# A change to a kernel

A Trainium2 kernel in raw Bass. Each change is traced through the code before it is run; then its result is given, and at the end why.

## The inputs

From the reference program:

~~~python
kernel_name = 'mk_decoder_preln_d2_seqx_r4_d52c7d'
~~~

The reference program's inputs, by name, type and shape:

~~~text
x: float32 [2, 1024, 256]
ctx_1024: float32 [2, 64, 256]
L0_attn_Wq: float32 [256, 1024]
L0_attn_Wkv: float32 [256, 2048]
L0_attn_Wo: float32 [1024, 256]
L0_attn_bo: float32 [256]
L0_attn_rel_emb: float32 [32, 16]
L0_xattn_Wq: float32 [256, 512]
L0_xattn_Wk: float32 [256, 512]
L0_xattn_Wv: float32 [256, 512]
L0_xattn_Wo: float32 [512, 256]
L0_xattn_bo: float32 [256]
L0_ffn_norm_weight: float32 [256]
L0_ffn_gate_weight: bfloat16 [8, 256]
L0_ffn_gate_bias: bfloat16 [8]
L0_ffn_mlp1_weight: bfloat16 [8, 512, 256]
L0_ffn_mlp1_bias: bfloat16 [8, 512]
L0_ffn_mlp2_weight: bfloat16 [8, 256, 256]
L0_ffn_mlp2_bias: bfloat16 [8, 256]
L1_attn_la_wqs: float32 [16, 256, 64]
L1_attn_la_wks: float32 [16, 256, 64]
L1_attn_la_wvs: float32 [16, 256, 64]
L1_attn_la_pw: float32 [1024, 256]
L1_attn_la_pb: float32 [256]
L1_attn_la_g: float32 [256]
L1_attn_la_b: float32 [256]
L1_attn_lf_w1: float32 [256, 1024]
L1_attn_lf_b1: float32 [1024]
L1_attn_lf_w2: float32 [1024, 256]
L1_attn_lf_b2: float32 [256]
L1_attn_lf_g: float32 [256]
L1_attn_lf_b: float32 [256]
L1_attn_sa_wqs: float32 [16, 256, 64]
L1_attn_sa_wks: float32 [16, 256, 64]
L1_attn_sa_wvs: float32 [16, 256, 64]
L1_attn_sa_pw: float32 [1024, 256]
L1_attn_sa_pb: float32 [256]
L1_attn_sa_g: float32 [256]
L1_attn_sa_b: float32 [256]
L1_attn_pf_w1: float32 [256, 1024]
L1_attn_pf_b1: float32 [1024]
L1_attn_pf_w2: float32 [1024, 256]
L1_attn_pf_b2: float32 [256]
L1_attn_pf_g: float32 [256]
L1_attn_pf_b: float32 [256]
L1_xattn_W_qa: float32 [8, 256, 256]
L1_xattn_b_qa: float32 [8, 256]
L1_xattn_W_ka: float32 [8, 256, 256]
L1_xattn_b_ka: float32 [8, 256]
L1_xattn_W_va: float32 [8, 256, 256]
L1_xattn_b_va: float32 [8, 256]
L1_xattn_W_qt: float32 [8, 256, 256]
L1_xattn_b_qt: float32 [8, 256]
L1_xattn_W_kt: float32 [8, 256, 256]
L1_xattn_b_kt: float32 [8, 256]
L1_xattn_W_vt: float32 [8, 256, 256]
L1_xattn_b_vt: float32 [8, 256]
L1_xattn_W_o: float32 [8, 256, 256]
L1_xattn_b_o: float32 [8, 256]
L1_xattn_W_ffn: float32 [8, 256, 256]
L1_xattn_b_ffn: float32 [8, 256]
L1_xattn_gamma: float32 [8, 256]
L1_xattn_beta: float32 [8, 256]
L1_xattn_gating_factor: float32 [8]
L1_ffn_Wg: float32 [256, 8]
L1_ffn_A: float32 [8, 256, 16]
L1_ffn_B: float32 [8, 16, 256]
~~~

## The kernel

This version passes the check below. Parts that the changes do not touch are left out, as marked.

~~~python
import math
from contextlib import ExitStack, contextmanager
import numpy as np
import concourse.bass as bass
from concourse import mybir
F32 = mybir.dt.float32
F32R = mybir.dt.float32r
BF16 = mybir.dt.bfloat16
ALU = mybir.AluOpType
ACT = mybir.ActivationFunctionType
AX = mybir.AxisListType
P = 128
D = 256
KC = D // P
B, T = 2, 1024
# ... lines 16 to 20 left out
CP = PT * P
# ... lines 22 to 24 left out
H0, DH = 16, 64
# ... lines 26 to 31 left out
SEG = 32
FF = 1024
EH, EHD = 8, 32
# ... lines 35 to 49 left out
class Banks:
    def __init__(self, sig, banks, units):
        self.sig, self.banks, self.units = sig, banks, units
        self.at = {u: i for i, u in enumerate(units)}
    def __call__(self, stage, n):
        return self.banks[self.at[stage, n] % len(self.banks)]
    def take(self, pe, stage, n):
        i = self.at[stage, n]
# ... lines 58 to 69 left out
def turn(nc, sig):
    with nc.Block() as block:
        yield block
    sig.clear()
def spread(ap, n):
    return ap.unsqueeze(2).broadcast_to([ap.shape[0], ap.shape[1], n])
def over_tiles(ap, n):
    return ap.unsqueeze(1).broadcast_to([ap.shape[0], n, ap.shape[1]])
def norm_buffers(sb, name, tiles=PT):
    return sb(f"{name}_st", [P, tiles, 6]), sb(f"{name}_mv", [P, tiles, 2]), sb(f"{name}_rs", [P, tiles])
def norm_stats(v, sig, ln, s, x, buffers):
    st, mv, _ = buffers
# ... lines 82 to 91 left out
    _, mv, rs = buffers
# ... lines 93 to 99 left out
def norm_apply(v, sig, ln, s, x, out, buffers):
    _, mv, rs = buffers
    v.wait_ge(sig(f"{ln}_rstd"), s + 1)
    for t in range(rs.shape[1]):
        v.tensor_scalar(out[:, t, :], x[:, t, :], mv[:, t, 0:1], rs[:, t:t + 1],
                        ALU.subtract, ALU.mult).then_inc(sig(f"{ln}_h"), 1)
# ... lines 106 to 109 left out
def part_columns(pe, sig, banks, stage, n, rows, ident, dt=F32):
    bank = banks.take(pe, stage, n)
    if dt != F32:
        bank = bank.bitcast(dt)
    for k in range(KC):
        for t in range(PT):
            last = pe.transpose(bank[:, (k * PT + t) * P:(k * PT + t + 1) * P], rows[:, t, k * P:(k + 1) * P], ident[:, :])
# ... lines 117 to 119 left out
        bank = banks.take(pe, stage, s * (count // 2) + u)
# ... lines 121 to 126 left out
def part_rows(pe, sig, banks, stage, n, cols, weight, pieces, width=D):
    bank = banks.take(pe, stage, n)
# ... lines 129 to 138 left out
        bank = banks.take(pe, stage, s * (count // 2) + u)
# ... lines 140 to 147 left out
    bank = banks.take(pe, stage, n)
# ... lines 149 to 153 left out
def top_two(v, sig, name, chain, logits, rev, w):
# ... lines 155 to 158 left out
    chain(v.tensor_tensor(eq[:, :, :], eq[:, :, :], revb, ALU.mult))
    chain(v.tensor_reduce(mark[:, :], eq[:, :, :], AX.X, ALU.max))
    chain(v.tensor_tensor(one[:, :, :], revb, spread(mark[:, :], E0), ALU.is_equal))
    chain(v.scalar_tensor_tensor(rest[:, :, :], one[:, :, :], -HUGE, logits[:, :, :], ALU.mult, ALU.add))
# ... lines 163 to 165 left out
def top_two_weights(v, sig, name, chain, rev, w, combine, s, made=False):
# ... lines 167 to 169 left out
    chain(v.tensor_tensor(eq[:, :, :], eq[:, :, :], revb, ALU.mult))
# ... lines 171 to 174 left out
    if not made:
        chain(v.tensor_scalar(first, w["e"][:, :], 1.0, None, ALU.add))
        chain(v.reciprocal(first, first))
        chain(v.tensor_tensor(second, first, w["e"][:, :], ALU.mult))
    chain(v.tensor_tensor(one[:, :, :], one[:, :, :], spread(first, E0), ALU.mult))
    chain(v.tensor_tensor(two[:, :, :], two[:, :, :], spread(second, E0), ALU.mult))
# ... lines 181 to 194 left out
def prepare(nc, A, S, K, psum, hT, raw, W):
    ident, identb, mhalf = K["ident"], K["identb"], K["mhalf"]
    with ExitStack() as ctx:
        sig = Signals(nc, ctx, "s")
        def sb(name, shape, dt=F32):
            return ctx.enter_context(nc.sbuf_tensor(f"s_{name}", shape, dt))
# ... lines 201 to 217 left out
        with nc.Block() as block:
            @block.sync
            def _(sp):
                for c in range(NCH):
                    sp.dma_start(x[:, c, :, :], A["x_rev"][c * CH:(c + 1) * CH, :].rearrange("(t p) d -> p t d", p=P)).then_inc(sig(f"ld_x{c}"), 16)
                sp.wait_ge(sig("table_out"), 4)
                sp.dma_start(S["table"][:, :], table[:, :]).then_inc(sig("st"), 16)
                sp.wait_ge(sig("zeroed"), 3)
                for wn in range(B * WIN):
                    sp.dma_start(S["vb"][wn, :, :], zero[:, :]).then_inc(sig("st_zero"), 16)
                sp.wait_ge(sig("st_zero"), 16 * B * WIN)
                sp.wait_ge(sig("bv_out"), 1)
                for hd in range(XH):
                    dst = S["vb"].rearrange("w (h k) n -> h w k n", h=XH)[hd, :, :, hd * DH:(hd + 1) * DH]
                    sp.dma_start(dst, vrow[:, hd * DH:(hd + 1) * DH]).then_inc(sig("st"), 16)
                sp.wait_ge(sig("kb_out"), 2)
                sp.dma_start(S["kb"].rearrange("w p n -> p w n"),
                             kb[:, :, :, :].rearrange("p w h k -> p w (h k)")).then_inc(sig("st"), 16)
                sp.wait_ge(sig("ek_out"), 2 * 4)
                sp.dma_start(S["ek"].rearrange("b p n -> p b n"),
                             ek[:, :, :, :, :].rearrange("p b s m k -> p b (s m k)")).then_inc(sig("st"), 16)
                sp.wait_ge(sig("ev_out"), 1)
                sp.dma_start(S["ev"].rearrange("b p n -> p b n"), ev[:, :, :]).then_inc(sig("st"), 16)
                sp.wait_ge(sig("st"), 16 * (1 + XH + 3))
            @block.gpsimd
            def _(g):
                def rstd(c):
                    norm_rstd(g, sig, f"n{c}", 0, norms[c], mhalf)
                g.memset(mhalf[:, :], -0.5).then_inc(sig("half"), 1)
                g.wait_ge(sig("half"), 1)
                rstd(0)
                g.memset(kb[:, :, :, :], 0.0).then_inc(sig("zeroed"), 1)
                rstd(1)
                g.wait_ge(sig("ld_b"), 16 * 4)
                for b in range(B):
                    g.tensor_tensor(hc[:, :, b * NKEY:(b + 1) * NKEY], ctxT[:, :, b * NKEY:(b + 1) * NKEY],
                                    pe_[:, :, :], ALU.add).then_inc(sig("hc"), 1)
                rstd(2)
                g.memset(ek[:, :, :, :, :], 0.0).then_inc(sig("zeroed"), 1)
                rstd(3)
                g.memset(zero[:, :], 0.0).then_inc(sig("zeroed"), 1)
            @block.scalar
            def _(a):
                for dst, src in ((emb[:, :], A["rel_emb"]), (hot[:, :], A["hot"])):
                    a.dma_start(dst, src).then_inc(sig("ld_table"), 16)
                for name in ("ident", "eye", "rev"):
                    a.dma_start(K[name][:, :], A[name]).then_inc(sig("ld_k"), 16)
                for dst, src in ((ctxT[:, :, :], A["ctxT"]), (pe_[:, :, :], A["posT"]),
                                 (wk[:, :, :], A["b_wk"]), (wv[:, :, :], A["b_wv"])):
                    a.dma_start(dst, src).then_inc(sig("ld_b"), 16)
                for dst, src in ((we[:, :, :, :], A["e_wk"]), (be[:, :, :], A["e_bk"]), (wev[:, :, :, :], A["e_wv"]),
                                 (bev[:, :], A["e_bv"]), (cs[:, :, :], A["e_kcs"]), (gate[:, :], A["e_gate"])):
                    a.dma_start(dst, src).then_inc(sig("ld_e"), 16)
                a.dma_start(raw[:, :, :].rearrange("p k n -> p (k n)"), A["a_wqkv"][0, :, :]).then_inc(sig("ld_raw"), 16)
                for c in range(4):
                    a.wait_ge(sig("table_ps"), c + 1)
                    a.activation(table[:, c * 512:(c + 1) * 512], psum[0:H0, c, :], ACT.Copy).then_inc(sig("table_out"), 1)
                a.wait_ge(sig("ld_e"), 16 * 6)
                a.activation(gate[:, :], gate[:, :], ACT.Sigmoid).then_inc(sig("gate"), 1)
                a.wait_ge(sig("zeroed"), 3)
                a.wait_ge(sig("bk_ps"), 1)
                for hd in range(2):
                    for hp in range(4):
                        keys = psum[hd * DH:(hd + 1) * DH, 4, hp * P:(hp + 1) * P].rearrange("p (w k) -> p w k", k=WK)
                        last = a.activation(kb[hd * DH:(hd + 1) * DH, :, hp, hd * WK:(hd + 1) * WK], keys, ACT.Copy)
                    last.then_inc(sig("kb_out"), 1)
                a.wait_ge(sig("ld_raw"), 16)
                a.activation(W[:, 0, :, :], raw[:, :, :], ACT.Copy).then_inc(sig("w_hi"), 1)
                for u, (c, k) in enumerate(units):
                    a.wait_ge(sig("hT_ps"), u + 1)
                    a.activation(hT[0][:, k, c * CH:(c + 1) * CH], psum[:, empty[u][0], :], ACT.Copy).then_inc(sig("hT_hi"), 1)
            @block.tensor
            def _(pe):
# ... lines 291 to 321 left out
                for u, (c, k) in enumerate(units):
# ... lines 323 to 325 left out
                    for t in range(NT):
                        last = pe.transpose(psum[:, bank, t * P:(t + 1) * P], h[:, c, t, k * P:(k + 1) * P], ident[:, :])
                    last.then_inc(sig("hT_ps"), 1)
            @block.vector
            def _(v):
# ... lines 331 to 338 left out
                v.tensor_copy(identb[:, :], ident[:, :])
# ... lines 340 to 343 left out
                chain(v.tensor_scalar(gate[:, :], gate[:, :], EHD ** -0.5, None, ALU.mult))
                for s in range(2):
                    v.wait_ge(sig("ek_ps"), s + 1)
                    for m in range(KC):
                        i = 2 * s + m
                        for sw, dst in ((0, t1), (1, t2)):
                            chain(v.scalar_tensor_tensor(dst[:, i, :], psum[:, 6 + s, (sw * KC + m) * P:(sw * KC + m + 1) * P],
                                                         be[:, 2 * s + sw, m:m + 1], cs[:, sw, :], ALU.add, ALU.mult))
                        chain(v.tensor_tensor(t1[:, i, :], t1[:, i, :], t2[:, i, :], ALU.add))
                        chain(v.tensor_scalar(t1[:, i, :], t1[:, i, :], gate[:, 0:1] if s else EHD ** -0.5, None, ALU.mult))
                    for hd in range(4):
                        rows = slice(hd * EHD, (hd + 1) * EHD)
                        for b in range(B):
                            last = v.tensor_copy(ek[rows, b, s, :, hd * NKEY:(hd + 1) * NKEY],
                                                 t1[rows, 2 * s:2 * s + 2, b * NKEY:(b + 1) * NKEY])
# ... lines 359 to 369 left out
def self_attention(nc, A, S, K, psum):
    ident = K["ident"]
    with ExitStack() as ctx:
        def sb(name, shape, dt=F32):
            return ctx.enter_context(nc.sbuf_tensor(f"a_{name}", shape, dt))
        hT = [sb("hT_hi", [P, KC, N], F32R), sb("hT_lo", [P, KC, N], F32R)]
        raws = [sb(f"raw{r}", [P, KC, 3 * P]) for r in range(2)]
        Ws = [sb(f"W{r}", [P, 2, KC, 3 * P], F32R) for r in range(2)]
        prepare(nc, A, S, K, psum, hT, raws[0], Ws[0])
        KT = T // P
        GQ = 2 * P
        QH, QL, KH, KL = (sb(n, [P, B, T], F32R) for n in ("QH", "QL", "KH", "KL"))
        V = sb("V", [P, B, KT, P])
        strip = sb("strip", [P, 2, 2, STRIP])
        RING, SUMS = 4, 12
# ... lines 385 to 391 stand in the diff
        NI, NG = len(tiles), len(tiles) // 2
        parts = [("k", 0), ("k", 1), ("q", 0), ("q", 1)] + [("v", c) for c in range(KT // 2)]
        NU = len(parts)
        ACT_V = NU - 4
        units = [(pair, b, what, c) for pair, b in blocks for what, c in parts]
        bank_p, bank_o = psum[:, 7, :], psum[:, 6, :]
        def unit_bank(u):
            return psum[:, u, :] if u < NU else bank_p
        def scores_banks(hl):
            return psum[:, 2 * hl:2 * hl + 2, :]
        def probs(st, j):
            n, hl = st // 2, st % 2
            qt = tiles[n][2]
            return pT[:, n // 2 % 2, hl, 4 * j:4 * j + 4, (qt % 2) * P:(qt % 2 + 1) * P]
        sig = Signals(nc, ctx, "a")
        with turn(nc, sig) as block:
            @block.sync
            def _(sp):
                def load_strips(pair):
                    for hl in range(2):
                        row = S["table"][pair * 2 + hl:pair * 2 + hl + 1, :]
                        sp.dma_start(strip[:, pair % 2, hl, :],
                                     bass.AP(row.tensor, row.offset, [[1, P], [1, STRIP]])).then_inc(sig(f"ld_strip{pair % 2}"), 16)
                def load_raw(pair):
                    sp.dma_start(raws[pair % 2][:, :, :].rearrange("p k n -> p (k n)"),
                                 A["a_wqkv"][pair, :, :]).then_inc(sig(f"ld_raw{pair % 2}"), 16)
                load_strips(0)
                load_raw(1)
                load_strips(1)
                for g in range(NG):
                    pair, b, qt = tiles[2 * g]
                    sp.wait_ge(sig("o_out"), g + 1)
                    sp.dma_start(S["oT"][pair, :, b * T + qt * P:b * T + qt * P + GQ], o[:, g % 2, :]).then_inc(sig(f"st{g % 2}"), 16)
                    if g % 8 == 2 and pair + 2 < HP:
                        sp.wait_ge(sig("w_lo"), pair + 1)
                        load_raw(pair + 2)
                    if g % 8 == 7 and pair + 2 < HP:
                        sp.wait_ge(sig("biased"), 4 * (g + 1))
                        load_strips(pair + 2)
                for r in range(2):
                    sp.wait_ge(sig(f"st{r}"), 16 * NG // 2)
            @block.tensor
            def _(pe):
                def scores(n):
                    _, b, qt = tiles[n]
                    if n % KT == 0:
                        pe.wait_ge(sig("proj_out"), NU * (n // KT) + 4)
                    if n:
                        pe.wait_ge(sig("biased"), 2 * n)
                    q = slice(qt * P, (qt + 1) * P)
                    for c in range(2):
                        k = slice(c * CH, (c + 1) * CH)
                        for i, (qq, kk) in enumerate(((QH, KH), (QL, KH), (QH, KL))):
                            for hl in range(2):
                                rows = slice(hl * DH, (hl + 1) * DH)
                                last = pe.matmul(scores_banks(hl)[:, c, :], qq[rows, b, q], kk[rows, b, k],
                                                 start=i == 0, stop=i == 2)
                                if c == 1 and i == 2:
# ... lines 450 to 456 stand in the diff
                        for k in range(4):
                            kt = 4 * j + k
                            last = pe.transpose(psum[:, 4 + j, k * P:(k + 1) * P], sm[:, st % RING, kt * P:(kt + 1) * P], ident[:, :])
                        last.then_inc(sig("p_ps"), 1)
                def values(g, half):
                    _, b, _ = tiles[2 * g]
                    if half == 0:
                        pe.wait_ge(sig("pT_act"), 4 * (g + 1))
                        pe.wait_ge(sig("pT_dve"), 4 * (g + 1))
                        pe.wait_ge(sig("proj_out"), NU * (2 * g // KT + 1))
                        if g:
                            pe.wait_ge(sig("o_out"), g)
# ... lines 469 to 483 stand in the diff
                    bank, W = unit_bank(u), Ws[pair % 2]
                    if u >= NU:
                        pe.wait_ge(sig("proj_out"), u)
                    if u % (2 * NU) == 0 and pair:
                        pe.wait_ge(sig("w_lo"), pair)
                    terms = passes(KC)
                    tok = slice(b * T + c * CH, b * T + (c + 1) * CH)
                    if what in "qk":
# ... lines 492 to 507 left out
                for n in range(NI):
                    if n + 1 < NI:
# ... lines 510 to 512 left out
                        values(n // 2 - 1, n % 2)
                    transposed(n, 1)
                    if NU + n < len(units):
                        project(NU + n)
                values(NG - 1, 0)
                values(NG - 1, 1)
            @block.scalar
            def _(a):
                def exps(st):
# ... lines 522 to 538 stand in the diff
                    a.wait_ge(sig("proj_ps"), u + 1)
                    if what == "k":
                        if u % NU == 0 and u >= 2 * NU:
                            a.wait_ge(sig("scores"), 2 * KT * (u // NU - 1))
                        last = a.activation(KH[:, b, c * CH:(c + 1) * CH], bank, ACT.Copy)
                    elif what == "q":
                        last = a.activation(QH[:, b, (1 - c) * CH:(2 - c) * CH], bank[:, ::-1], ACT.Copy, scale=-DH ** -0.5)
                    else:
                        if u % NU == ACT_V and u >= 2 * NU:
                            a.wait_ge(sig("o_ps"), KT // 2 * (u // NU - 1))
                        last = a.activation(V[:, b, 2 * c:2 * c + 2, :], bank.rearrange("p (t s n) -> p t s n", t=2, s=2)[:, :, 0, :], ACT.Copy)
                    last.then_inc(sig("proj_hi"), 1)
                def split(pair):
                    a.wait_ge(sig(f"ld_raw{pair % 2}"), 16 * ((pair + 1) // 2))
                    if pair > 1:
                        a.wait_ge(sig("proj_ps"), 2 * NU * (pair - 1))
                    a.activation(Ws[pair % 2][:, 0, :, :], raws[pair % 2][:, :, :], ACT.Copy).then_inc(sig("w_hi"), 1)
                for u in range(NU):
                    project(u)
                exps(0)
# ... lines 559 to 565 stand in the diff
                    emptied(2 * n + 1)
                    if n + 1 < NI:
                        exps(2 * n + 3)
                    if NU + n < len(units):
# ... lines 570 to 577 stand in the diff
                    n, hl = st // 2, st % 2
                    pair, b, qt = tiles[n]
                    if st >= RING:
                        v.wait_ge(sig("p_ps"), 2 * (st - RING + 1))
                    v.wait_ge(sig("scores"), st + 1)
                    if n % (2 * KT) == 0:
                        v.wait_ge(sig(f"ld_strip{pair % 2}"), 32 * (pair // 2 + 1))
                    at = st % SUMS
                    v.tensor_tensor_reduce(out=sm[:, st % RING, :], in0=scores_banks(hl).rearrange("p c n -> p (c n)"),
                                           in1=strip[:, pair % 2, hl, qt * P:qt * P + T],
                                           scale=1.0, scalar=HUGE, op0=ALU.add, op1=ALU.min,
                                           accum_out=mn[:, at:at + 1]).then_inc(sig("biased"), 1)
# ... lines 590 to 604 stand in the diff
                    v.wait_ge(sig("proj_hi"), u + 1)
                    if what == "k":
                        tok = slice(c * CH, (c + 1) * CH)
                        last = v.tensor_tensor(KL[:, b, tok], bank, KH[:, b, tok].bitcast(F32), ALU.subtract)
                    elif what == "q":
                        tok = slice((1 - c) * CH, (2 - c) * CH)
                        last = v.scalar_tensor_tensor(QL[:, b, tok], bank[:, ::-1], -DH ** -0.5, QH[:, b, tok].bitcast(F32),
                                                      ALU.mult, ALU.subtract)
                    else:
                        rows = V[:, b, 2 * c:2 * c + 2, :]
                        last = v.tensor_tensor(rows, rows, bank.rearrange("p (t s n) -> p t s n", t=2, s=2)[:, :, 1, :], ALU.add)
                    last.then_inc(sig("proj_out"), 1)
                def split(pair):
                    v.wait_ge(sig("w_hi"), pair)
                    v.tensor_tensor(Ws[pair % 2][:, 1, :, :], raws[pair % 2][:, :, :], Ws[pair % 2][:, 0, :, :].bitcast(F32),
                                    ALU.subtract).then_inc(sig("w_lo"), 1)
                for u in range(NU):
# ... lines 622 to 630 stand in the diff
                        biased(2 * n + 2)
                    emptied(2 * n)
# ... lines 633 to 644 stand in the diff
        def _(sp):
            for s, part in enumerate(rows):
                for dst, src in part:
                    sp.dma_start(dst, src).then_inc(have(f"rows{s}"), 16)
        @block.scalar
        def _(a):
            for name, dst, src in weights:
                a.dma_start(dst, src).then_inc(have(name), 16)
        @block.gpsimd
        def _(g):
            if zeros is not None:
                g.memset(zeros, 0.0)
def cross_and_mixture(nc, A, S, K, psum):
    ident, identb, mhalf, rev = K["ident"], K["identb"], K["mhalf"], K["rev"]
    with ExitStack() as ctx:
        sig, have = Signals(nc, ctx, "b"), Signals(nc, ctx, "bw")
        def sb(name, shape, dt=F32):
            return ctx.enter_context(nc.sbuf_tensor(f"b_{name}", shape, dt))
# ... lines 663 to 671 left out
        XR = 3
# ... lines 673 to 679 left out
        pT = sb("pT", [P, CP])
# ... lines 681 to 719 left out
        def loaded(eng, s):
            if s < 2:
                eng.wait_ge(have(f"rows{s}"), 16 * 4)
# ... lines 723 to 729 left out
        with turn(nc, sig) as block:
            @block.sync
            def _(sp):
                def fetch(s):
                    sp.wait_ge(sig("ay_out"), s - 1)
                    sp.wait_ge(sig("bv_ps"), 2 * (s - 1))
                    for dst, src in inputs(s):
                        sp.dma_start(dst, src).then_inc(sig(f"ld{s % 2}"), 16)
                def store(s):
                    r = s % 2
                    sp.wait_ge(sig("x3"), s + 1)
                    sp.dma_start(S["x3"][s * CP:(s + 1) * CP, :].rearrange("(t p) d -> p t d", p=P),
                                 x3[:, r, :, :]).then_inc(sig(f"st{r}"), 16)
                    grid = S["x3p"].rearrange("(b i s t l) d -> b s l i t d", b=B, i=SEG, s=BP, t=PT)
                    for l in range(P // SEG):
                        sp.dma_start(grid[s // BP, s % BP, l, :, :, :],
                                     x3[l * SEG:(l + 1) * SEG, r, :, :]).then_inc(sig(f"st{r}"), 16)
                for s in every_step:
                    if s + 2 < NP:
                        fetch(s + 2)
                    if s > 1:
                        store(s - 2)
                for r in range(2):
                    sp.wait_ge(sig(f"st{r}"), 16 * (1 + P // SEG) * NP // 2)
            @block.tensor
            def _(pe):
                def attention(stage, s):
# ... lines 757 to 761 left out
                    elif stage == "bT":
                        pe.wait_ge(sig("bn_h"), PT * (s + 1))
                        part_columns(pe, sig, banks, "bT", s, h, ident)
# ... lines 765 to 777 left out
                    elif stage == "bp":
                        pe.wait_ge(sig("b_probs"), s + 1)
                        bank = banks.take(pe, "bp", s)
                        for t in range(PT):
                            last = pe.transpose(bank[:, t * P:(t + 1) * P],
                                                pr[:, t * XH:(t + 1) * XH, :].rearrange("p g k -> p (g k)"), ident[:, :])
                        last.then_inc(sig("bp_ps"), 1)
                    elif stage == "bv":
                        pe.wait_ge(sig("bp_out"), s + 1)
                        for u in range(2):
                            bank = banks.take(pe, "bv", 2 * s + u)
                            for i in range(2):
                                m = 2 * u + i
                                last = pe.matmul(bank[:, i * CP:(i + 1) * CP], vb[:, r, m * P:(m + 1) * P], pT[:, :], start=True, stop=True)
# ... lines 792 to 796 left out
                def gating(stage, s):
# ... lines 798 to 809 left out
                    elif stage == "mc":
                        pe.wait_ge(sig("m_combine"), s + 1)
                        bank = banks.take(pe, "mc", s)
                        for t in range(PT):
                            last = pe.transpose(bank[0:E0, t * P:(t + 1) * P], comb[:, s % 2, t, :], ident[:, :])
# ... lines 815 to 822 left out
                def up(s, e):
                    pe.wait_ge(have("w1"), 16)
                    for part in range(2):
                        bank = banks.take(pe, "m1", 2 * (s * E0 + e) + part)
                        for m in range(KC):
                            at = e * 2 * I0 + part * I0 + m * P
                            for k in range(KC):
                                last = pe.matmul(bank[:, m * CP:(m + 1) * CP], w1[:, k, at:at + P], nT[:, s % 2, k, :],
# ... lines 831 to 852 left out
            @block.scalar
            def _(a):
# ... lines 855 to 860 left out
                def high(s, e):
# ... lines 862 to 865 left out
                    a.activation(act_hi[:, e % 2, :, :], act[:, e % 2, :, :], ACT.Copy).then_inc(sig("m_hi"), 1)
                for s in every_step:
                    front, middle, back = s < NP, 0 < s <= NP, s > 1
                    p, q = s - 1, s - 2
                    if back:
# ... lines 871 to 878 left out
                        a.activation(acc[:, :, :], tiles_of(banks("mb", q)), ACT.Copy).then_inc(sig("mb_out"), 1)
                    if middle:
# ... lines 881 to 883 left out
                        a.activation(nT[:, p % 2, :, :], halves(banks("mT", p).bitcast(BF16)[:, 0:2 * CP]), ACT.Copy).then_inc(sig("mT_out"), 1)
                    if back:
                        sigmoid(q, 3)
                    if front:
                        a.wait_ge(sig("bT_ps"), s + 1)
                        a.activation(hT[:, :, :], halves(banks("bT", s)), ACT.Copy).then_inc(sig("bT_out"), 1)
# ... lines 890 to 892 left out
                    if front:
                        for u in range(2):
                            a.wait_ge(sig("bq_ps"), 2 * s + u + 1)
                            a.activation(qT[:, 2 * u:2 * u + 2, :], halves(banks("bq", 2 * s + u)), ACT.Copy,
                                         scale=DH ** -0.5).then_inc(sig("bq_out"), 1)
# ... lines 898 to 907 left out
                    if front:
                        a.wait_ge(sig("bp_ps"), s + 1)
                        a.activation(pT[:, :], banks("bp", s)[:, 0:CP], ACT.Copy).then_inc(sig("bp_out"), 1)
# ... lines 911 to 913 left out
                    if middle:
# ... lines 915 to 917 left out
                        a.activation(cT[:, p % 2, :], banks("mc", p)[0:E0, 0:CP], ACT.Copy).then_inc(sig("mc_out"), 1)
                    if back:
                        sigmoid(q, 7)
                    if front:
                        for u in range(2):
                            a.wait_ge(sig("bv_ps"), 2 * s + u + 1)
                            a.activation(bo[:, 2 * u:2 * u + 2, :], halves(banks("bv", 2 * s + u)), ACT.Copy).then_inc(sig("bv_out"), 1)
# ... lines 925 to 927 left out
            @block.gpsimd
            def _(g):
# ... lines 930 to 934 left out
                def gated(s, e):
# ... lines 936 to 939 left out
                    g.tensor_tensor(gs[:, n % ER, :, :], gate[:, n % ER, :, :], sg[:, n % ER, :, :], ALU.mult).then_inc(sig("m_gs"), 1)
# ... lines 941 to 945 left out
                for s in every_step:
# ... lines 947 to 952 left out
                    if middle:
                        g.wait_ge(sig("m_ss"), PT * s)
                        g.tensor_scalar(ss[:, :], ss[:, :], 1.0 / D, EPS, ALU.mult, ALU.add).then_inc(sig("m_ms"), 1)
# ... lines 956 to 974 left out
                    if front:
                        g.wait_ge(sig("b_inv"), s + 1)
                        g.tensor_tensor(pr[:, :, :], pr[:, :, :], spread(mx[:, :], WK), ALU.mult).then_inc(sig("b_probs"), 1)
# ... lines 978 to 991 left out
            @block.vector
            def _(v):
# ... lines 994 to 1009 left out
                def activated(s, e):
# ... lines 1011 to 1015 left out
                    v.scalar_tensor_tensor(act[:, e % 2, :, :], lin[:, n % ER, :, :], 1.0 - LIMIT, gs[:, n % ER, :, :],
                                           ALU.max, ALU.mult).then_inc(sig("m_act"), 1)
                def weighted(s, e):
# ... lines 1019 to 1021 left out
                    for t in range(PT):
                        last = v.scalar_tensor_tensor(acc[:, t, :], banks("m2", n)[:, t * D:(t + 1) * D],
                                                      comb[:, s % 2, t, e:e + 1], acc[:, t, :], ALU.mult, ALU.add)
                    last.then_inc(sig("m2_out"), 1)
                for s in every_step:
# ... lines 1027 to 1030 left out
                    if middle:
                        rows, normed = x2[:, p % XR, :, :], xc[:, p % 2, :, :]
                        norm_stats(v, sig, "mn", p, rows, mn)
                    if back:
                        clipped(q, 1)
                    if middle:
                        norm_apply(v, sig, "mn", p, rows, normed, mn)
                        for t in range(PT):
# ... lines 1039 to 1041 left out
                            v.scalar_tensor_tensor(junk[:, t, :], normed[:, t, :], 1.0, normed[:, t, :], ALU.mult, ALU.mult,
# ... lines 1043 to 1055 left out
                    if middle:
# ... lines 1057 to 1059 left out
                        for t in range(PT):
                            v.scalar_tensor_tensor(nr[:, t, :], normed[:, t, :], ss[:, t:t + 1], nw[:, :],
                                                   ALU.mult, ALU.mult).then_inc(sig("m_normed"), 1)
# ... lines 1063 to 1093 left out
                    if front:
                        v.wait_ge(sig("b_exp"), s + 1)
                        chain(v.tensor_reduce(mx[:, :], pr[:, :, :], AX.X, ALU.add))
                        v.reciprocal(mx[:, :], mx[:, :]).then_inc(sig("b_inv"), 1)
# ... lines 1098 to 1136 left out
def group_attention(nc, A, S, K, psum, ph, normed_first):
    ident, mhalf, eye = K["ident"], K["mhalf"], K["eye"]
    src = S["x3"] if normed_first else S["a2p"]
    with ExitStack() as ctx:
        sig, have = Signals(nc, ctx, ph), Signals(nc, ctx, f"{ph}w")
        def sb(name, shape, dt=F32):
            return ctx.enter_context(nc.sbuf_tensor(f"{ph}_{name}", shape, dt))
        wqkv = sb("wqkv", [P, 3, 2, KC, H0 * DH], F32R)
# ... lines 1145 to 1154 left out
        val = sb("val", [P, PT, H0 * DH])
# ... lines 1156 to 1189 left out
        def loaded(eng, s):
            if s < 2:
                eng.wait_ge(have(f"rows{s}"), 16)
# ... lines 1193 to 1198 left out
        with turn(nc, sig) as block:
            @block.sync
            def _(sp):
                def fetch(s):
                    if normed_first:
                        sp.wait_ge(sig("dl_h"), PT * (s - 1))
                    else:
                        sp.wait_ge(sig("e_pb"), s - 1)
                        sp.wait_ge(sig("dT_ps"), s - 1)
                    dst, rows = rows_in(s)
                    sp.dma_start(dst, rows).then_inc(sig(f"ld_x{s % 2}"), 16)
                def fetch_residual(s):
                    r = s % 2
                    if s >= 2:
                        sp.wait_ge(sig("result"), s - 1)
                    sp.dma_start(x[:, r, :, :], S["x3p"][s * CP:(s + 1) * CP, :].rearrange("(t p) d -> p t d", p=P)
                                 ).then_inc(sig(f"ld_res{r}"), 16)
                def store(s):
                    sp.wait_ge(sig("result"), s + 1)
                    if normed_first:
                        grid = S["a2p"].rearrange("(b i s t l) d -> b s l i t d", b=B, i=SEG, s=BP, t=PT)
                        for l in range(P // SEG):
                            sp.dma_start(grid[s // BP, s % BP, l, :, :, :],
                                         w[l * SEG:(l + 1) * SEG, :, :]).then_inc(sig("st"), 16)
                    else:
                        sp.dma_start(S["x4p"][s * CP:(s + 1) * CP, :].rearrange("(t p) d -> p t d", p=P),
                                     w[:, :, :]).then_inc(sig("st"), 16)
                for i, (name, both, buffer) in enumerate(split[4:]):
                    sp.wait_ge(sig("w_lo"), 4 + i)
                    sp.dma_start(whole(both, buffer), A[f"{ph}_{name}"]).then_inc(have(name), 16)
                if not normed_first:
                    fetch_residual(0)
                    fetch_residual(1)
                for s in range(NP):
                    if s + 2 < NP:
                        fetch(s + 2)
                    store(s)
                    if not normed_first and s + 2 < NP:
                        fetch_residual(s + 2)
                sp.wait_ge(sig("st"), STORES * NP)
            @block.tensor
            def _(pe):
                def scores(s, t):
                    for par in range(2):
                        bank = banks.take(pe, "ds", 4 * s + 2 * t + par)
                        half_rows = slice(par * DH, (par + 1) * DH)
# ... lines 1245 to 1250 left out
                def values(s, t):
                    pe.wait_ge(sig("d_blocks"), PT * s + t + 1)
                    pe.wait_ge(sig("dv_out"), 4 * s + 2 * (t + 1))
                    for n in range(2):
                        bank = banks.take(pe, "do", 4 * s + 2 * t + n)
                        for i in range(4):
                            m = 4 * n + i
                            for par in range(2):
                                last = pe.matmul(bank[par * DH:(par + 1) * DH, i * P:(i + 1) * P],
                                                 val[:, t, (2 * m + par) * DH:(2 * m + par + 1) * DH],
                                                 blocks[:, t, par * HP + m, :], start=True, stop=True)
                        last.then_inc(sig("do_ps"), 1)
                def columns(s):
# ... lines 1264 to 1267 left out
                    part_columns(pe, sig, banks, "dT", s, e[:, s % 2, :, :], ident)
                for s in range(NP + 1):
# ... lines 1270 to 1292 left out
                    if back:
                        pe.wait_ge(sig("a1"), s)
                        part_columns(pe, sig, banks, "fT", s - 1, z, ident)
# ... lines 1296 to 1313 left out
            @block.scalar
            def _(a):
                def high_part(which):
                    for name, both, buffer in which:
                        a.wait_ge(have(name), 16)
                        a.activation(both[:, 0, :, :], whole(both, buffer), ACT.Copy).then_inc(sig("w_hi"), 1)
                def columns(s):
# ... lines 1321 to 1323 left out
                    a.activation(eT[:, 0, :, :], halves(banks("dT", s)), ACT.Copy).then_inc(sig("dT_hi"), 1)
                high_part(split[:1])
                for s in range(NP + 1):
                    front, back = s < NP, s > 0
                    if front:
# ... lines 1329 to 1331 left out
                        for u in range(4):
# ... lines 1333 to 1335 left out
                            a.activation(qT[:, 2 * u:2 * u + 2, :], halves(banks("dq", 4 * s + u)), ACT.Copy,
                                         scale=DH ** -0.5).then_inc(sig("dq_out"), 1)
                        for u in range(4):
# ... lines 1339 to 1341 left out
                            a.activation(val[:, u // 2, (u % 2) * 512:(u % 2 + 1) * 512], banks("dv", 4 * s + u), ACT.Copy).then_inc(sig("dv_out"), 1)
                    if back:
# ... lines 1344 to 1346 left out
                        a.activation(zT[:, 0, :, :], halves(banks("fT", s - 1)), ACT.Copy).then_inc(sig("fT_hi"), 1)
# ... lines 1348 to 1353 left out
                    if back:
# ... lines 1355 to 1358 left out
                        for u in range(4):
# ... lines 1360 to 1368 left out
                            a.activation(h1[:, 0, 2 * u:2 * u + 2, :], whole_h1[u % 2][:, :, :], ACT.Copy).then_inc(sig("h1_hi"), 1)
                    if front:
# ... lines 1371 to 1374 left out
                        for i in range(4):
                            a.wait_ge(sig("do_ps"), 4 * s + i + 1)
                            t, n = i // 2, i % 2
                            a.activation(oT[:, 0, 4 * n:4 * n + 4, t * P:(t + 1) * P],
                                         banks("do", 4 * s + i).rearrange("p (m q) -> p m q", m=4), ACT.Copy).then_inc(sig("do_hi"), 1)
                        if not back:
                            high_part(split[4:])
            @block.gpsimd
            def _(g):
# ... lines 1384 to 1397 left out
                for s in range(NP + 1):
                    front, back = s < NP, s > 0
                    if back:
                        norm_rstd(g, sig, "dn", s - 1, dn, mhalf)
                        g.wait_ge(sig("dn_h"), PT * s)
                        chain(g.tensor_tensor(z[:, :, :], z[:, :, :], over_tiles(vec[:, 1, :], PT), ALU.mult))
# ... lines 1404 to 1410 left out
                    if front:
                        for t in range(PT):
                            n = PT * s + t
                            g.wait_ge(sig("d_inv"), n + 1)
                            g.tensor_tensor(pr[:, t, :, :], pr[:, t, :, :], spread(mx[:, t, :], SEG),
                                            ALU.mult).then_inc(sig("d_scaled"), 1)
# ... lines 1417 to 1421 left out
                    if back:
# ... lines 1423 to 1425 left out
                        chain(g.tensor_tensor(w[:, :, :], w[:, :, :], over_tiles(vec[:, 4, :], PT), ALU.mult))
# ... lines 1427 to 1432 left out
            @block.vector
            def _(v):
# ... lines 1435 to 1460 left out
                def inverse(s, t):
                    v.wait_ge(sig("d_exp"), PT * s + t + 1)
                    chain(v.tensor_reduce(mx[:, t, :], pr[:, t, :, :], AX.X, ALU.add))
                    v.reciprocal(mx[:, t, :], mx[:, t, :]).then_inc(sig("d_inv"), 1)
                def transposed(s, t):
# ... lines 1466 to 1468 left out
                    for q in range(P // SEG):
                        part = slice(q * SEG, (q + 1) * SEG)
                        last = v.transpose(blocks[part, t, :, part], pr[part, t, :, :])
# ... lines 1472 to 1481 left out
                def outputs(s, which):
                    for i in which:
                        v.wait_ge(sig("do_hi"), 4 * s + i + 1)
                        at = (slice(4 * (i % 2), 4 * (i % 2) + 4), slice(i // 2 * P, (i // 2 + 1) * P))
                        v.tensor_tensor(oT[:, 1, at[0], at[1]], banks("do", 4 * s + i).rearrange("p (m q) -> p m q", m=4),
                                        oT[:, 0, at[0], at[1]].bitcast(F32), ALU.subtract).then_inc(sig("do_out"), 1)
# ... lines 1488 to 1496 left out
                for s in range(NP + 1):
# ... lines 1498 to 1523 left out
                    if front:
                        shifted(s, 0)
                        shifted(s, 1)
                        inverse(s, 0)
                        inverse(s, 1)
# ... lines 1529 to 1539 left out
                    if front:
                        if s + 1 < NP:
                            low_columns("dT", s + 1, eT)
                        outputs(s, range(4))
# ... lines 1544 to 1556 left out
def context_and_low_rank(nc, A, S, K, psum, out):
    ident, mhalf, rev = K["ident"], K["mhalf"], K["rev"]
    with ExitStack() as ctx:
        sig, have = Signals(nc, ctx, "e"), Signals(nc, ctx, "ew")
        def sb(name, shape, dt=F32):
            return ctx.enter_context(nc.sbuf_tensor(f"e_{name}", shape, dt))
# ... lines 1563 to 1579 left out
        pT = sb("pT", [P, EH, CP])
# ... lines 1581 to 1600 left out
        with turn(nc, sig) as block:
            @block.sync
            def _(sp):
                grid = out.rearrange("b (j s t l) d -> b s l j t d", j=SEG, s=BP, t=PT)
                for s in range(NP):
                    sp.wait_ge(sig("fo_out"), s + 1)
                    for l in range(P // SEG):
                        sp.dma_start(grid[s // BP, s % BP, l, :, :, :],
                                     o[l * SEG:(l + 1) * SEG, s % 2, :, :]).then_inc(sig(f"st{s % 2}"), 16)
                for r in range(2):
                    sp.wait_ge(sig(f"st{r}"), 16 * (P // SEG) * NP // 2)
            @block.tensor
            def _(pe):
                def attention(stage, s, i):
                    n = s * per.get(stage, 1) + i
                    if stage == "eT":
                        pe.wait_ge(sig("en_h"), PT * (s + 1))
                        part_columns(pe, sig, banks, "eT", s, h, ident)
# ... lines 1619 to 1636 left out
                    elif stage == "ep":
# ... lines 1638 to 1640 left out
                        for j in range(4):
                            last = pe.transpose(bank[:, j * P:(j + 1) * P], pr[:, t, 4 * m + j, :], ident[:, :])
                        last.then_inc(sig("ep_ps"), 1)
                    elif stage == "eo":
                        pe.wait_ge(sig("ep_out"), NU * (s + 1))
                        bank = banks.take(pe, "eo", n)
                        for j in range(4):
                            hd = 4 * i + j
                            last = pe.matmul(bank[j * EHD:(j + 1) * EHD, 0:CP], ev[:, s // BP, hd * EHD:(hd + 1) * EHD], pT[:, hd, :],
                                             start=True, stop=True)
                        last.then_inc(sig("eo_ps"), 1)
                def behind(stage, s):
# ... lines 1653 to 1656 left out
                    elif stage == "gT":
                        pe.wait_ge(sig("e_xn"), s + 1)
                        part_columns(pe, sig, banks, "gT", s, y, ident)
# ... lines 1660 to 1663 left out
                    elif stage == "fT":
                        pe.wait_ge(sig("fn_h"), PT * (s + 1))
                        part_columns(pe, sig, banks, "fT", s, f, ident)
# ... lines 1667 to 1686 left out
            def _(a):
                def columns(stage, s, cols, reader, count):
# ... lines 1689 to 1691 left out
                    a.activation(cols[:, :, :], halves(banks(stage, s)), ACT.Copy).then_inc(sig(f"{stage}_out"), 1)
                def ranks(s):
# ... lines 1694 to 1696 left out
                    a.activation(hwT[:, 0, :], banks("fh", s)[:, 0:CP], ACT.Copy).then_inc(sig("fh_out"), 1)
                def exps(s, i):
# ... lines 1699 to 1707 left out
                def probs(s, i):
# ... lines 1709 to 1712 left out
                    a.activation(pT[:, 4 * m:4 * m + 4, t * P:(t + 1) * P],
                                 banks("ep", NU * s + i).rearrange("p (h q) -> p h q", h=4), ACT.Copy).then_inc(sig("ep_out"), 1)
                for s in every_step:
# ... lines 1716 to 1730 left out
                    if front:
# ... lines 1732 to 1735 left out
                        for m in range(KC):
# ... lines 1737 to 1739 left out
                            a.activation(oT[:, m, :], banks("eo", KC * s + m)[:, 0:CP], ACT.Copy).then_inc(sig("eo_out"), 1)
# ... lines 1741 to 1743 left out
            def _(g):
# ... lines 1745 to 1754 left out
                def probs(s, i):
                    g.wait_ge(sig("e_inv"), NU * s + i + 1)
                    part = pr[:, i // KC, 4 * (i % KC):4 * (i % KC) + 4, :]
                    g.tensor_tensor(part, part, spread(total[:, i, :], P), ALU.mult).then_inc(sig("e_probs"), 1)
# ... lines 1759 to 1785 left out
            def _(v):
                chain = Chain(v, sig("v_chain"))
                def first_stats(s):
                    v.wait_ge(have(f"rows{s}"), 16)
# ... lines 1790 to 1813 left out
                def inverse(s, i):
                    v.wait_ge(sig("es_out"), NU * s + i + 1)
                    v.reciprocal(total[:, i, :], total[:, i, :]).then_inc(sig("e_inv"), 1)
# ... lines 1817 to 1887 left out
def program(nc, A, out):
    def scratch(name, shape, dt=F32):
        return nc.dram_tensor(name, shape, dt, kind="Internal").ap()
    S = {"table": scratch("table", [H0, 2 * T]),
         "kb": scratch("kb", [B * WIN, P, 4 * 2 * WK]), "vb": scratch("vb", [B * WIN, P, 512]),
         "ek": scratch("ek", [B, P, 2 * KC * 4 * NKEY]), "ev": scratch("ev", [B, P, D]),
         "oT": scratch("oT", [HP, P, N]), "x3": scratch("x3", [N, D]), "x3p": scratch("x3p", [N, D]),
         "a2p": scratch("a2p", [N, D]), "x4p": scratch("x4p", [N, D])}
    with ExitStack() as ctx:
        K = {name: ctx.enter_context(nc.sbuf_tensor(name, shape, dt))
             for name, shape, dt in (("ident", [P, P], F32), ("identb", [P, P], BF16), ("eye", [P, SEG], F32),
                                     ("rev", [P, E0], F32), ("mhalf", [P, N // P], F32))}
        psum = ctx.enter_context(nc.psum_tensor("psum", [P, 8, 512], F32))
# ... lines 1901 to 1913 left out
def _tables():
# ... lines 1915 to 1926 left out
        both = np.stack([np.cos(ang), np.sin(ang) * sign])
# ... lines 1928 to 1930 left out
    return {"hot": hot, "posT": _pieces(sinus.T), "e_kcs": rotary(np.tile(np.arange(NKEY), B)), "e_cs": rotary(strided),
            "ident": np.eye(P, dtype=f32), "eye": np.tile(np.eye(SEG, dtype=f32), (P // SEG, 1)),
# ... lines 1933 to 1995 left out
~~~

## The check

Each version is built for the chip and then run in the instruction-level simulator with its race detector on. The run must end, and the outputs must be finite and agree with the reference within bounds. A version can fail by a data race, a semaphore race, a deadlock, NaN or inf, wrong values, a read of memory that it has not written, or a refusal by the build. The simulator fills memory that was never written with NaN and refuses most reads of bytes that still belong to an earlier tile. The race detector takes semaphore waits and drains, with what follows from them, as order. Queue order serves between TensorE's matmuls and transposes, except in the row-tile case below; on another engine it does not order a compute instruction's write after an earlier compute instruction's read, whatever the distance. It also counts as data races, when nothing orders them, two engines on one PSUM bank and 32-partition quadrant, reads included; two matmuls from different row tiles of one tiling mode into one bank and quadrant; and two Pool instructions in which different Q7 cores both read or both write the same 16 partitions, the cores being counted from each operand's start partition. A wait on an engine's compute instruction covers its earlier compute instructions. Most reads of SBUF or PSUM bytes last written under another tensor's name are refused, padding included.

## Change 1, to the kernel above

~~~diff
--- before.py
+++ after.py
@@ -385,7 +385,6 @@
         sm = sb("sm", [P, RING, T])
         mn, rsum = sb("mn", [P, SUMS]), sb("rsum", [P, SUMS])
         pT = sb("pT", [P, 2, 2, KT, GQ])
-        inv = sb("inv", [P, GQ])
         o = sb("o", [P, 2, GQ])
         blocks = [(pair, b) for pair in range(HP) for b in range(B)]
         tiles = [(pair, b, qt) for pair, b in blocks for qt in range(KT)]
@@ -450,7 +449,7 @@
                                     last.then_inc(sig("scores"), 1)
                 def transposed(n, hl):
                     st = 2 * n + hl
-                    pe.wait_ge(sig("exps"), st + 1)
+                    pe.wait_ge(sig("scaled"), st + 1)
                     for j, emptied in enumerate(("pT_act", "pT_dve")):
                         if st:
                             pe.wait_ge(sig(emptied), st)
@@ -469,15 +468,9 @@
                     for kt in range(half * KT // 2, (half + 1) * KT // 2):
                         for hl in range(2):
                             rows = slice(hl * DH, (hl + 1) * DH)
-                            pe.matmul(bank_o[rows, 0:GQ], V[:, b, kt, rows], pT[:, g % 2, hl, kt, :],
-                                      start=kt == 0, stop=kt == KT - 1)
+                            last = pe.matmul(bank_o[rows, 0:GQ], V[:, b, kt, rows], pT[:, g % 2, hl, kt, :],
+                                             start=kt == 0, stop=kt == KT - 1)
                     if half:
-                        pe.wait_ge(sig("inverse"), g + 1)
-                        for t in range(2):
-                            for hl in range(2):
-                                at = (4 * g + 2 * t + hl) % SUMS
-                                last = pe.matmul(bank_o[hl * DH:(hl + 1) * DH, GQ + t * P:GQ + (t + 1) * P],
-                                                 rsum[:, at:at + 1].broadcast_to([P, DH]), ident[:, :], start=True, stop=True)
                         last.then_inc(sig("o_ps"), 1)
                 def project(u):
                     pair, b, what, c = units[u]
@@ -522,17 +515,17 @@
                     a.wait_ge(sig("biased"), st + 1)
                     at = st % SUMS
                     if st >= SUMS:
-                        a.wait_ge(sig("o_ps"), st // 4 - 2)
+                        a.wait_ge(sig("scaled"), st - SUMS + 1)
                     a.activation(sm[:, st % RING, :], sm[:, st % RING, :], ACT.Exp, scale=-1.0,
                                  bias=mn[:, at:at + 1], accum_out=rsum[:, at:at + 1]).then_inc(sig("exps"), 1)
                 def emptied(st):
                     a.wait_ge(sig("p_ps"), 2 * st + 1)
                     a.activation(probs(st, 0), psum[:, 4, :].rearrange("p (k q) -> p k q", k=4), ACT.Copy).then_inc(sig("pT_act"), 1)
-                def spread_inverse(g):
+                def stored(g):
                     a.wait_ge(sig("o_ps"), g + 1)
-                    if g:
-                        a.wait_ge(sig("o_out"), g)
-                    a.activation(inv[:, :], bank_o[:, GQ:2 * GQ], ACT.Copy).then_inc(sig("inv_out"), 1)
+                    if g >= 2:
+                        a.wait_ge(sig(f"st{g % 2}"), 16 * (g // 2))
+                    a.activation(o[:, g % 2, :], bank_o[:, 0:GQ], ACT.Copy).then_inc(sig("o_out"), 1)
                 def project(u):
                     _, b, what, c = units[u]
                     bank = unit_bank(u)
@@ -559,7 +552,7 @@
                 exps(1)
                 for n in range(NI):
                     if n % 2 == 0 and n > 2:
-                        spread_inverse(n // 2 - 2)
+                        stored(n // 2 - 2)
                     emptied(2 * n)
                     if n + 1 < NI:
                         exps(2 * n + 2)
@@ -570,8 +563,14 @@
                         project(NU + n)
                     if n % (2 * KT) == 2 and n // (2 * KT) + 1 < HP:
                         split(n // (2 * KT) + 1)
-                spread_inverse(NG - 2)
-                spread_inverse(NG - 1)
+                stored(NG - 2)
+                stored(NG - 1)
+            @block.gpsimd
+            def _(g):
+                for st in range(2 * NI):
+                    at = st % SUMS
+                    g.wait_ge(sig("inverse"), st + 1)
+                    g.tensor_scalar(sm[:, st % RING, :], sm[:, st % RING, :], rsum[:, at:at + 1], None, ALU.mult).then_inc(sig("scaled"), 1)
             @block.vector
             def _(v):
                 def biased(st):
@@ -590,15 +589,10 @@
                 def emptied(st):
                     v.wait_ge(sig("p_ps"), 2 * st + 2)
                     v.tensor_copy(probs(st, 1), psum[:, 5, :].rearrange("p (k q) -> p k q", k=4)).then_inc(sig("pT_dve"), 1)
-                def inverted(g):
-                    v.wait_ge(sig("exps"), 4 * (g + 1))
-                    part = rsum[:, 4 * g % SUMS:4 * g % SUMS + 4]
-                    v.reciprocal(part, part).then_inc(sig("inverse"), 1)
-                def normed(g):
-                    v.wait_ge(sig("inv_out"), g + 1)
-                    if g >= 2:
-                        v.wait_ge(sig(f"st{g % 2}"), 16 * (g // 2))
-                    v.tensor_tensor(o[:, g % 2, :], bank_o[:, 0:GQ], inv[:, :], ALU.mult).then_inc(sig("o_out"), 1)
+                def inverted(st):
+                    v.wait_ge(sig("exps"), st + 1)
+                    at = st % SUMS
+                    v.reciprocal(rsum[:, at:at + 1], rsum[:, at:at + 1]).then_inc(sig("inverse"), 1)
                 def project(u):
                     _, b, what, c = units[u]
                     bank = unit_bank(u)
@@ -622,9 +616,9 @@
                     project(u)
                 biased(0)
                 biased(1)
+                inverted(0)
                 for n in range(NI):
-                    if n % 2 == 0 and n > 2:
-                        normed(n // 2 - 2)
+                    inverted(2 * n + 1)
                     if n and NU + n - 1 < len(units):
                         project(NU + n - 1)
                     if n + 1 < NI:
@@ -633,12 +627,10 @@
                     if n + 1 < NI:
                         biased(2 * n + 3)
                     emptied(2 * n + 1)
-                    if n % 2:
-                        inverted(n // 2)
+                    if n + 1 < NI:
+                        inverted(2 * n + 2)
                     if n % (2 * KT) == 3 and n // (2 * KT) + 1 < HP:
                         split(n // (2 * KT) + 1)
-                normed(NG - 2)
-                normed(NG - 1)
 def start(nc, have, rows, weights, zeros=None):
     with nc.Block() as block:
         @block.sync
~~~

### Trace

1. Hunks in order.
- H1 drops `inv`.
- H2: `transposed` waits on `scaled` instead of `exps` before reading `sm[:, st % RING]` into banks 4 and 5.
- H3: `values` loses the `inverse` wait and the `rsum` broadcast matmuls into `bank_o[:, GQ:2*GQ]`; `o_ps` moves to the last value matmul.
- H4: `exps` guards `rsum` with `scaled` instead of `o_ps`; `spread_inverse` becomes `stored`, an ACT copy of `bank_o[:, 0:GQ]` into `o`, raising `o_out` and waiting on `st0`/`st1`.
- H5, H6: calls renamed to `stored`; a new Pool block scales `sm` in place by `rsum[:, at]` and raises `scaled`.
- H7: `inverted` works per step on one `rsum` column; `normed` is removed.
- H8, H9: the Vector loop calls `inverted(0)`, `inverted(2n+1)`, `inverted(2n+2)`.

2. Numbers. KT = 8, NU = 8, RING = 4, SUMS = 12, GQ = 256. HP is left out; H0 = 16 heads in pairs gives 8, so NI = 128, NG = 64, steps 0..255.

3. Counts. `inverted` runs for st = 0, then 1 and 2 (n = 0), 3 and 4 (n = 1), up to 253 and 254 (n = 126), then 255 (n = 127, where `inverted(256)` is skipped). That is 256 increments in step order, so Pool's `wait_ge(sig("inverse"), st + 1)` names reciprocal st. `scaled` has 256 increments from Pool alone. `o_out` comes from ACT alone: `stored(0)` at n = 4, `stored(61)` at n = 126, then 62 and 63, 64 in all, which matches SP's `o_out >= g + 1`. Each changed compute semaphore has one producer.

4. Is the new Pool instruction legal? `sm` and `rsum` are fp32 SBUF tensors starting at partition 0 with 128 partitions, so no PSUM operand is involved. The Trainium skill, GPSIMD Engine Reference, warns that consecutive Pool instructions are no barrier between Q7 cores. Here core k reads and writes partitions 16k..16k+15 in every operand, so no core touches another's partitions. Consecutive steps also use different `sm` slots and `rsum` columns.

5. `rsum` column st % 12. ACT writes it (`accum_out`, raising `exps`). Vector waits `exps >= st + 1` and inverts in place. Pool waits `inverse >= st + 1` and reads. The rewrite at st + 12 waits `scaled >= st - SUMS + 1`: exps(12) waits for 1, which is Pool's step 0 on column 0, and exps(255) waits for 244, which is step 243, with 243 % 12 = 3 = 255 % 12. The ring closes on that line.

6. `sm` slot st % 4. The chain is biased(st), exps(st) via `biased`, reciprocal via `exps`, Pool via `inverse`, PE via `scaled`. The rewrite biased(st + 4) waits `p_ps >= 2 * (st + 1)`, the last transpose of step st, which follows Pool's write. Example: biased(4) waits for 2, both halves of step 0. Ordered.

7. `mn` lost the `o_ps` wait only on ACT's side. Its rewrite is biased(st + 12), which waits for `p_ps` of step st + 8; that follows `scaled`, `inverse` and `exps` of st + 8, covering exps(st). No gap.

8. `bank_o` (bank 6). `stored(g)` reads after `o_ps >= g + 1`, now attached to the matmul kt = 7, hl = 1 of half 1. The Trainium skill, TensorE, states that matmuls end in program order, so this covers the group. `values(g + 1, 0)` waits `o_out >= g + 1` before writing again. Vector no longer touches bank 6 in the loop. Bank 6 also serves unit 6 at the start; values(0, 0) waits `proj_out >= 8`, and stored(0) follows through `o_ps`. The two hl groups write partitions 0-63 and 64-127, different quadrants, each with `start=kt == 0`, and all 256 columns read are written.

9. `o[:, g % 2]`. stored(2) waits `st0 >= 16`, the store of g = 0; stored(63) waits `st1 >= 496`, the 31st odd store (g = 61). Can a later DMA fill that count? The store of g is issued only after `o_out >= g + 1`, which stored(g) itself raises, so only one DMA per semaphore is in flight.

10. `pT` and `V` reuse. emptied(st) overwrites `pT[:, n // 2 % 2]` after `p_ps` of step st, a PE instruction. For group 2 (n = 4), values(0, 0) and values(0, 1) were issued at n = 2 and 3, before transposed(4, 0), so the wait covers them. The `V` guard `o_ps >= 4 * (u // NU - 1)` keeps its count of one per group.

11. Does the longer chain deadlock? Lines 492-512 are partly left out; the position of transposed(n, 0) relative to scores(n + 1) is not printed.
- Start: Vector runs biased(0), biased(1), inverted(0), inverted(1), which need exps(0) and exps(1). ACT issues both before its loop, needing only `biased`. Pool scales 0 and 1, freeing transposed(0, 0) and (0, 1).
- Trip n, step 2n: transposed(n, 0) needs inverted(2n), issued at the end of Vector trip n-1 after emptied(2n-1), which needs transposed(n-1, 1), earlier on PE. It needs exps(2n), in ACT trip n-1 after emptied(2n-2) and biased(2n), both earlier.
- Step 2n+1: inverted(2n+1) opens Vector trip n and needs exps(2n+1), in ACT trip n-1 after emptied(2n-1) and biased(2n+1). All belong to trip n-1.
- If scores(n + 1) comes first on PE, it waits `biased >= 2n + 2`, raised in trip n-1; at n + 1 = 8k it waits `proj_out >= 8k + 4`, units issued several trips earlier. If it comes after transposed(n, 0), Vector's biased(2n+2) waits for it, but inverted(2n) and inverted(2n+1) precede that. Neither order blocks.

12. `stored` in the cycle. stored(0) at ACT n = 4 needs values(0, 1) from PE trip 3, which needs transposes and `pT_act`/`pT_dve >= 4` of trips 0-3, none depending on ACT trip 4. values(1, 0) in PE trip 4 waits `o_out >= 1`, raised first thing in ACT trip 4. Does SP block the `st` wait? After store g = 7, SP waits `biased >= 32` (ACT trip 14's time); stored(9) at n = 22 needs only store 7. After g = 2 it waits `w_lo >= 1`, from split(1) at n = 3. At the tail, values(63, 0) waits `o_out >= 63`; stored(62) needs values(62, 1) from PE trip 127 and comes after ACT's last emptied, which needs transposed(127, 1), issued before. It completes.

13. Values. A row of `sm` is one query per partition, and `rsum[:, at]` holds that partition's reciprocal sum, so scaling before the transpose normalises each query's probabilities. The sum is at least 1 because the bias is the row minimum of the negated scores, so the reciprocal is finite. The product with `V` then needs no further factor, in fp32 as before.

14. Weighing. No race, cycle, unwritten read or illegal operand was found, and SBUF use shrinks. The riskiest new access is Pool's in-place write of `sm[:, st % RING]` with its read of `rsum`, closed by `g.wait_ge(sig("inverse"), st + 1)` before it, and by `pe.wait_ge(sig("scaled"), st + 1)` and `a.wait_ge(sig("scaled"), st - SUMS + 1)` after it. The version is expected to pass.

Verdict before the run: it passes the check (chance of passing: 90 in 100).

### Result

The version passed the check. It also gave the right result on a Trainium2 chip.

## Why change 1 passed

A near version failed with a data race:

~~~text
PsumBankConflict: PSUM bank conflict (core 0): PE WRITE(psum) and the earlier Activation READ(psum) both use PSUM bank 6, partitions 0-31, and nothing orders them: the earlier instruction is Activation instruction #70 and engine PE is only synchronized with Activation instructions through #67.
Prior Instruction I-7516 : ACT Activation wait:S[a_o_ps]>=1 out=[dt.float32@a_o_set:[[512, 128], [1, 256]]] in=[dt.float32@psum_set+3072:[[4096, 128], [1, 256]], 0, 1, 0] func=ActivationFunctionType.Copy  update:S[a_o_out]++1
[cut]
~~~

From that version to this one:

~~~diff
--- before.py
+++ after.py
@@ -399,6 +399,4 @@
         def scores_banks(hl):
             return psum[:, 2 * hl:2 * hl + 2, :]
-        def outputs(g):
-            return bank_o[:, g % 2 * GQ:(g % 2 + 1) * GQ]
         def probs(st, j):
             n, hl = st // 2, st % 2
@@ -466,10 +464,10 @@
                         pe.wait_ge(sig("pT_dve"), 4 * (g + 1))
                         pe.wait_ge(sig("proj_out"), NU * (2 * g // KT + 1))
-                        if g > 1:
-                            pe.wait_ge(sig("o_out"), g - 1)
+                        if g:
+                            pe.wait_ge(sig("o_out"), g)
                     for kt in range(half * KT // 2, (half + 1) * KT // 2):
                         for hl in range(2):
                             rows = slice(hl * DH, (hl + 1) * DH)
-                            last = pe.matmul(outputs(g)[rows, :], V[:, b, kt, rows], pT[:, g % 2, hl, kt, :],
+                            last = pe.matmul(bank_o[rows, 0:GQ], V[:, b, kt, rows], pT[:, g % 2, hl, kt, :],
                                              start=kt == 0, stop=kt == KT - 1)
                     if half:
@@ -528,5 +526,5 @@
                     if g >= 2:
                         a.wait_ge(sig(f"st{g % 2}"), 16 * (g // 2))
-                    a.activation(o[:, g % 2, :], outputs(g), ACT.Copy).then_inc(sig("o_out"), 1)
+                    a.activation(o[:, g % 2, :], bank_o[:, 0:GQ], ACT.Copy).then_inc(sig("o_out"), 1)
                 def project(u):
                     _, b, what, c = units[u]
~~~

The weakest place is PSUM bank 6. TensorE writes `bank_o[rows, 0:GQ]` in `values`, and ScalarE now reads it in `stored`. The read follows `a.wait_ge(sig("o_ps"), g + 1)`. The next group's write follows `if g: pe.wait_ge(sig("o_out"), g)`, so values(1, 0) waits for stored(0).

The near version alternated halves of the bank through `outputs(g)` and waited only `if g > 1` for `o_out >= g - 1`. That orders reuse of the same columns, not of the bank. The message's prior instruction I-7516 waits on `a_o_ps>=1` and reads 256 columns at `+3072` (6 × 512): stored(0). The PE write is not named, but the code fixes it as values(1, 0), which had no `o_out` wait and wrote columns 256 to 511. Its wait `pT_act >= 8` reaches only emptied(7), which exps(9) and project(11) separate from stored(0), matching #67 and #70; values(1, 1) follows transposed(4, 1), whose wait `pT_act >= 9` covers stored(0).

The deciding rule comes from the check and the message: two engines on one bank and quadrant need ordering. The Trainium skill, PSUM — Partial Sum Buffer, agrees: disjoint columns of one bank and quadrant still collide, giving status 1004 and wrong reads. The near version on a chip: not run.

The new Pool scaling is held by `g.wait_ge(sig("inverse"), st + 1)` before it, and by `pe.wait_ge(sig("scaled"), st + 1)` and `a.wait_ge(sig("scaled"), st - SUMS + 1)` after it.

The trace in hindsight. Step 8 decided it by finding the `o_out` wait before the next write to bank 6; it did not name the bank-and-quadrant rule, and step 14 ranked Pool's write as riskier.

Step 12 has one false phrase and one loose one. "`pT_act`/`pT_dve >= 4` of trips 0-3": four increments are steps 0-3, trips 0 and 1. "`biased >= 32` (ACT trip 14's time)": Vector raises it, with biased(31) in its trip 14. Neither changes the finding.

Step 2 inferred HP = 8 from a left-out line; steps 10 to 12 rested on the partly left-out PE loop. The completed run settles the deadlock doubt of steps 11 and 12, and the correct outputs settle step 13.

To carry over. When a change moves the reader of a PSUM output to another engine or splits one bank into alternating column halves, check that the next matmul into that bank and quadrant waits for the latest read of it, not only for the read of the same columns.
